# A change to a kernel

A Trainium2 kernel in raw Bass. Each change is traced through the code before it is run; then its result is given, and at the end why.

## The inputs

From the reference program:

~~~python
kernel_name = 'mk_prb_d1_jaxref_r4_5739b7'
~~~

The reference program's inputs, by name, type and shape:

~~~text
L0_attn_x: float32 [2, 4096, 256]
L0_attn_W_qkv: float32 [256, 768]
L0_attn_b_qkv: float32 [768]
L0_ffn_W_exp: float32 [256, 1024]
L0_ffn_b_exp: float32 [1024]
L0_ffn_up_weights: float32 [10, 512, 2, 2]
L0_ffn_up_bias: float32 [1024]
L0_ffn_down_weights: float32 [10, 512, 2, 2]
L0_ffn_W_con: float32 [1024, 256]
L0_ffn_b_con: float32 [256]
L0_ffn_down_bias: float32 [256]
~~~

## The kernel

This version passes the check below. Parts that the changes do not touch are left out, as marked.

~~~python
# ... lines 1 to 4 stand in the diff
BF16 = mybir.dt.bfloat16
F32R = mybir.dt.float32r
ALU = mybir.AluOpType
ACT = mybir.ActivationFunctionType
AX_X = mybir.AxisListType.X
P = 128
BANK = 512
EPS = 1e-5
HEADS = 16
class Chain:
    def __init__(self, engine, sem, done=0):
        self.engine, self.sem, self.done = engine, sem, done
    def __call__(self, instruction):
        self.done = self.done + 1
        instruction.then_inc(self.sem, 1)
        self.engine.wait_ge(self.sem, self.done)
def attention_and_butterfly_ffn(nc, x, w_qkv, b_qk_columns, b_v, w_exp, b_exp, up_planes, up_bias_columns, down_planes,
                                w_con_t, b_con, down_bias, out):
    B, N, D = x.shape
    HD = D // HEADS
    KD = D // P
    TILES = B * N // P
    CT = BANK // P
    CHUNKS = TILES // CT
    HID = w_exp.shape[1]
    HT = HID // P
    STAGES = up_planes.shape[0]
    PAIRS = HID // 2
    QB = 2048
    SUPER = B * N * HEADS // QB
    QG = QB // BANK
    QT = QB // P
    KT = N // P
# ... lines 38 to 56 stand in the diff
    out_tiles = out.rearrange("b (t p) d -> p (b t) d", p=P)
    with ExitStack() as ctx:
        before_ffn = ctx.enter_context(ExitStack())
        def sb(name, shape, dt=F32, until=ctx):
            return until.enter_context(nc.sbuf_tensor(name, shape, dt))
        def sem(name):
            return ctx.enter_context(nc.semaphore(name))
        psum = ctx.enter_context(nc.psum_tensor("psum", [P, 8, BANK], F32))
# ... lines 65 to 70 left out
        w_down_t = sb("w_down_t", [P, KD, HID])
        planes = sb("planes", [P, 2, 4, PAIRS], until=before_ffn)
# ... lines 73 to 78 stand in the diff
        wqkv = sb("wqkv", [P, KD, 3 * D], until=prepare)
        bqk = sb("bqk", [P, 2 * KD], until=prepare)
        bv = sb("bv", [P, D], until=prepare)
        btail = sb("btail", [P, 2, D], until=prepare)
        stats = sb("stats", [P, 2 * CT, 6], until=prepare)
        mv = sb("mv", [P, 2 * CT, 2], until=prepare)
        std = sb("std", [P, 2, CT], until=prepare)
        rstd = sb("rstd", [P, 2, CT], until=prepare)
        eps = sb("eps", [P, 1], until=prepare)
        wait_slot = sb("wait_slot", [P, 1], until=prepare)
        xn = sb("xn", [P, 2 * CT, D], until=prepare)
# ... lines 90 to 98 stand in the diff
                for first, part, copies in ((0, 0, 2), (2, 1, 1)):
                    src = q_dram[part:part + 1, rows, QB * half:QB * half + QB].to_broadcast([copies, HD, QB])
                    dst = q_rows[slot][lower + HD * first:lower + HD * (first + copies), :].bitcast(F32)
                    sp.dma_start(dst, src).then_inc(s_q[slot], 16)
        def load_k(sp, head, slot):
            rows = bass.ds(HD * head, HD)
            for half in range(2):
                for first, count in ((0, 2), (2, 1)):
# ... lines 107 to 112 stand in the diff
        s_x = [sem(f"x_loaded{n}") for n in range(2)]
        s_moments = sem("moments_done")
# ... lines 115 to 118 left out
        s_xt_ps = sem("xt_transposed")
        s_xt = sem("xt_copied")
# ... lines 121 to 126 stand in the diff
        s_v_out = [sem(f"v_stored{n}") for n in range(2)]
        s_xt_out = [sem(f"xt_stored{n}") for n in range(2)]
        def from_chunk(m):
# ... lines 130 to 143 stand in the diff
                nc.gpsimd.memset(ident[:, :], 0.0).then_inc(s_ident, 1)
# ... lines 145 to 153 left out
                nc.gpsimd.tensor_tensor(btail[:, 0, :], btail[:, 0, :], btail[:, 1, :], ALU.add).then_inc(s_res, 1)
# ... lines 155 to 161 left out
            def _(sp):
# ... lines 163 to 172 left out
                def step(c, i, p, before, left):
# ... lines 174 to 179 stand in the diff
                        sp.wait_ge(s_moments, 2 * CT * (c + 3))
                        sp.dma_start(y[:, bass.ds(CT * c + 4 * CT, CT), :],
                                     x_tiles[:, bass.ds(CT * c + 4 * CT, CT), :]).then_inc(s_x[p], 16)
                    b, of_row = c // (CHUNKS // B), c % (CHUNKS // B)
                    sp.wait_ge(s_xt, KD * c + KD)
                    sp.dma_start(xnt_dram[:, :, bass.ds(BANK * c, BANK)], xnt[:, KD * p:KD * p + KD, :]).then_inc(s_xt_out[p], 16)
                    for m in range(2 * KD):
                        sp.wait_ge(s_parts, 2 * KD * c + m + 1)
                        rows = bass.ds(D * b + P * (m % KD), P)
# ... lines 189 to 198 stand in the diff
                    act.wait_ge(s_moments, 2 * CT * c + 2 * CT)
# ... lines 200 to 205 left out
                for k in range(KD):
                    nc.scalar.copy(xnt[:, k, :], ps_xt[:, k, :]).then_inc(s_xt, 1)
                act.wait_ge(s_w, 16 * 5)
                def step(c, i, p, before, left):
                    def copy_next(q):
# ... lines 211 to 214 left out
                        for k in range(KD):
                            nc.scalar.copy(xnt[:, KD * q + k, :], ps_xt[:, k, :]).then_inc(s_xt, 1)
                    for m in range(2 * KD):
                        if m == KD and left > 1:
                            copy_next(1 - p)
                        act.wait_ge(s_qk_ps, 2 * KD * c + m + 1)
                        if before:
# ... lines 222 to 230 stand in the diff
                    return y[:, bass.ds(CT * c + t, 1), :].rearrange("p o d -> p (o d)")
# ... lines 232 to 255 left out
                def low_part(c, m):
                    dve.wait_ge(s_high, 2 * KD * c + m + 1)
                    high = in_chunk_order(m, parts[:, PARTS * m, :].bitcast(F32))
                    nc.vector.scalar_tensor_tensor(in_chunk_order(m, parts[:, PARTS * m + 1, :]), from_chunk(m),
                                                   bqk[:, m:m + 1], high, ALU.add, ALU.subtract).then_inc(s_parts, 1)
                def step(c, i, p, before, left):
                    if left > 2:
                        moments(c + 2, i + 1, p)
                    for m in range(KD):
# ... lines 265 to 272 stand in the diff
                        dve.wait_ge(s_v_ps, 2 * c + t + 1)
                        dst = v_sb[:, HEADS * p:HEADS * p + HEADS, 2 * HD * t:2 * HD * t + 2 * HD]
# ... lines 275 to 281 stand in the diff
                    pe.wait_ge(s_xn, CT * c + CT)
                    if not first:
                        pe.wait_ge(s_xt, KD * c)
                    for k in range(KD):
                        for t in range(CT):
                            last = nc.tensor.transpose(ps_xt[:, k, P * t:P * t + P],
                                                       xn[:, CT * p + t, P * k:P * k + P], ident[:, :])
                    last.then_inc(s_xt_ps, 1)
# ... lines 290 to 292 left out
                def step(c, i, p, before, left):
# ... lines 294 to 296 left out
                    for m in range(2 * KD):
# ... lines 298 to 302 left out
                        last.then_inc(s_qk_ps, 1)
                    if before:
                        pe.wait_ge(s_v, 2 * c)
                    for t in range(CT):
                        for k in range(KD):
                            last = nc.tensor.matmul(ps_v[:, t // 2, (t % 2) * D:(t % 2) * D + D],
                                                    xnt[:, KD * p + k, P * t:P * t + P],
# ... lines 310 to 361 stand in the diff
            for p in range(2):
                engine.wait_ge(s_v_out[p], 16 * CHUNKS // 2)
                engine.wait_ge(s_xt_out[p], 16 * CHUNKS // 2)
        with nc.Block() as block:
            @block.gpsimd
            def _(pool):
                wait_for_stores(pool)
                nc.gpsimd.memset(probs[0:MAX_PARTS, 0, :], 1.0).then_inc(s_ones, 1)
                ones = Chain(pool, s_set)
                ones(nc.gpsimd.memset(v_cols[:, :, HD:HD + 1], 1.0))
                ones(nc.gpsimd.memset(v_cols[:, :, HD + 1:VW], 0.0))
                chain = Chain(pool, s_fold)
                chain(nc.gpsimd.memset(w_up[:, 2, :], 0.0))
# ... lines 375 to 419 stand in the diff
                sp.wait_ge(s_ones, 1)
                for slot in range(2):
# ... lines 422 to 472 stand in the diff
                    nc.vector.tensor_copy(neg_parts[:, 0:QT], neg_max[:, :]).then_inc(s_fin, 1)
                def low_part(m):
# ... lines 475 to 628 stand in the diff
        xn_low = sb("xn_low", [P, 2 * KD, BANK], F32R)
        gelus = sb("gelus", [P, 2, BANK])
        hidden_high = sb("hidden_high", [P, HT, BANK], F32R)
        hidden_low = sb("hidden_low", [P, HT, BANK], F32R)
# ... lines 633 to 671 left out
                def step(c, p, more=True):
                    if more:
                        sp.wait_ge(s_xp, c + 1)
                        load(c + 2, p)
                    sp.wait_ge(s_d, c + 1)
                    tiles = bass.ds(CT * c, CT)
                    sp.dma_start(out_tiles[:, tiles, :], y[:, tiles, :]).then_inc(s_out, 16)
# ... lines 679 to 727 left out
                def step(c, i, p, first):
                    up(c, i, p, first)
                    down(c, p, first)
# ... lines 731 to 737 left out
                def step(c, i, p, first):
                    for m in range(HT):
                        act.wait_ge(s_h_ps, HT * c + m + 1)
                        if not first or m >= 2:
                            act.wait_ge(s_h_low, HT * c + m - 1)
                        nc.scalar.activation(gelus[:, m % 2, :], ps_h[:, m % 4, :], ACT.Gelu,
                                             bias=bias_up[:, 1, m:m + 1]).then_inc(s_h, 1)
                        act.wait_ge(s_h, HT * c + m + 1)
                        nc.scalar.copy(hidden_high[:, m, :], gelus[:, m % 2, :]).then_inc(s_h_high, 1)
# ... lines 747 to 776 left out
                def step(c, i, p, left):
                    for m in range(HT):
                        dve.wait_ge(s_h_high, HT * c + m + 1)
                        nc.vector.tensor_tensor(hidden_low[:, m, :], gelus[:, m % 2, :], hidden_high[:, m, :].bitcast(F32),
                                                ALU.subtract).then_inc(s_h_low, 1)
                    if left > 1:
                        split_xn(c + 1, i + p, 1 - p)
                    dve.wait_ge(s_d_ps, c + 1)
                    tiles = y[:, bass.ds(CT * c, CT), :]
                    nc.vector.tensor_tensor(tiles, ps_d[:, :, 0:D], tiles, ALU.add).then_inc(s_d, 1)
# ... lines 787 to 791 left out
def kernel(L0_attn_x, L0_attn_W_qkv, L0_attn_b_qkv, L0_ffn_W_exp, L0_ffn_b_exp, L0_ffn_up_weights, L0_ffn_up_bias,
# ... lines 793 to 800 left out
    D = L0_attn_x.shape[-1]
# ... lines 802 to 812 left out
    for name, a in data.items():
        a = np.ascontiguousarray(a)
        arrays[f"in_{name}"] = a
        args.append(nc.dram_tensor(f"in_{name}", a.shape, mybir.dt.from_np(a.dtype), kind="ExternalInput").ap())
# ... lines 817 to 821 left out
~~~

## The check

Each version is built for the chip and then run in the instruction-level simulator with its race detector on. The run must end, and the outputs must be finite and agree with the reference within bounds. A version can fail by a data race, a semaphore race, a deadlock, NaN or inf, wrong values, a read of memory that it has not written, or a refusal by the build. The simulator fills memory that was never written with NaN and refuses most reads of bytes that still belong to an earlier tile.

## Change 1, to the kernel above

~~~diff
--- before.py
+++ after.py
@@ -1,4 +1,5 @@
 from contextlib import ExitStack
+from itertools import accumulate
 import concourse.bass as bass
 from concourse import mybir
 F32 = mybir.dt.float32
@@ -38,19 +39,22 @@
     PARTS = 2
     ROWS = 3 * HD
     VW = 32
-    REGIONS = QT * N // (2 * BANK)
     MAX_PARTS = 2
     HALF_N = N // 2
     HALF_P = P // 2
     UNITS = KT // 2
     EXPS = QG * KT
-    ITEMS = REGIONS + 1
-    TURN_POS = 4
-    AHEAD = 14
-    BEHIND = 4
-    LEAD = 6
+    PIECES = N // BANK
+    TILES_ALL = SUPER * QT
+    UNITS_ALL = SUPER * UNITS
+    TURN_TILE = 2
+    AHEAD = QT + 5
+    COLUMNS = PIECES - 1
+    WEIGHT_OPS = 36
+    LOWEST = -3.4e38
     q_dram = nc.dram_tensor("q_parts", [PARTS, B * D, N], F32, kind="Internal").ap()
     k_dram = nc.dram_tensor("k_parts", [PARTS, B * D, N], F32, kind="Internal").ap()
+    diff_dram = nc.dram_tensor("k_difference_parts", [PARTS, B * D, BANK], F32, kind="Internal").ap()
     v_dram = nc.dram_tensor("v_columns", [B * HEADS, P, KT, HD], F32, kind="Internal").ap()
     xnt_dram = nc.dram_tensor("xn_transposed", [P, KD, B * N], F32, kind="Internal").ap()
     x_tiles = x.rearrange("b (t p) d -> p (b t) d", p=P)
@@ -73,6 +77,7 @@
         fold = sb("fold", [P, 3, PAIRS], until=before_ffn)
         q_rows = [sb("q_rows0", [P, QB], F32R, until=before_ffn)]
         k_rows = [sb("k_rows0", [P, HALF_N], F32R, until=before_ffn)]
+        k_diff = [sb("k_diff0", [P, BANK], F32R, until=before_ffn)]
         prepare = ctx.enter_context(ExitStack())
         def row(vector, n=P):
             return vector.rearrange("(a d) -> a d", a=1).to_broadcast([n, vector.shape[0]])
@@ -90,9 +95,11 @@
         xnt = sb("xnt", [P, 2 * KD, BANK], until=prepare)
         v_sb = sb("v_sb", [P, 2 * HEADS, CT * HD], until=prepare)
         parts = sb("parts", [P, 2 * KD * PARTS, BANK], F32R, until=prepare)
+        k_kept = sb("k_kept", [P, KD, BANK], until=prepare)
+        diff_parts = sb("diff_parts", [P, KD * PARTS, BANK], F32R, until=prepare)
         s_q = [sem(f"q_rows_loaded{n}") for n in range(4)]
         s_k = [sem(f"k_rows_loaded{n}") for n in range(2)]
-        LOADS = 4
+        LOADS, K_LOADS = 4, 6
         def load_q(sp, head, half, slot):
             rows = bass.ds(HD * head, HD)
             for lower in (0, HALF_P):
@@ -107,6 +114,10 @@
                     src = k_dram[0:count, rows, HALF_N * half:HALF_N * half + HALF_N]
                     lower = HALF_P * half + HD * first
                     sp.dma_start(k_rows[slot][lower:lower + HD * count, :].bitcast(F32), src).then_inc(s_k[slot], 16)
+            for first, count in ((0, 2), (2, 1)):
+                lower = HALF_P + HD * first
+                sp.dma_start(k_diff[slot][lower:lower + HD * count, :].bitcast(F32), diff_dram[0:count, rows, :])\
+                  .then_inc(s_k[slot], 16)
         ps_xt, ps_qk, ps_v = psum[:, 0:2, :], psum[:, 2:6, :], psum[:, 6:8, :]
         s_w = sem("weights_loaded")
         s_ident = sem("ident_made")
@@ -121,6 +132,11 @@
         s_qk_ps = sem("qk_multiplied")
         s_high = sem("high_part_done")
         s_parts = sem("parts_done")
+        s_kept = sem("k_kept")
+        s_diff = sem("k_difference_done")
+        s_diff_high = sem("k_difference_high_part")
+        s_diff_low = sem("k_difference_split")
+        s_diff_out = sem("k_difference_stored")
         s_v_ps = sem("v_multiplied")
         s_v = sem("v_done")
         s_parts_out = [sem(f"parts_stored{n}") for n in range(2 * KD)]
@@ -130,14 +146,11 @@
             return ps_qk[:, m, :].rearrange("p (k t) -> p k t", t=QT) if m < KD else ps_qk[:, m, :]
         def in_chunk_order(m, dst):
             return dst.rearrange("p (t k) -> p k t", t=QT) if m < KD else dst
-        def chunk_loop(engine, step):
-            for p in range(2):
-                step(p, 0, p, p, CHUNKS - p)
-            with engine.Fori(1, CHUNKS // 2 - 2) as i:
-                for p in range(2):
-                    step(2 * i + p, i, p, 2, CHUNKS)
-            for c in range(CHUNKS - 4, CHUNKS):
-                step(c, c // 2, c % 2, 2, CHUNKS - c)
+        def chunk_loop(step):
+            for c in range(CHUNKS):
+                step(c, c // 2, c % 2, min(c, 2), CHUNKS - c)
+        IN_ROW = CHUNKS // B
+        DIFF_FROM, DIFF_TO = IN_ROW - 2, IN_ROW - 1
         with nc.Block() as block:
             @block.gpsimd
             def _(pool):
@@ -174,6 +187,7 @@
                     if left == 4:
                         for m in range(2 * KD):
                             sp.wait_ge(s_parts_out[m], 16 * (CHUNKS // B))
+                        sp.wait_ge(s_diff_out, 16 * KD)
                         load_k(sp, 0, 0)
                         load_q(sp, 0, 0, 0)
                     if left > 4:
@@ -189,10 +203,16 @@
                         dst = (q_dram if m < KD else k_dram)[:, rows, bass.ds(BANK * of_row, BANK)]
                         sp.dma_start(dst.rearrange("n r k -> r n k"), parts[:, PARTS * m:PARTS * m + PARTS, :].bitcast(F32))\
                           .then_inc(s_parts_out[m], 16)
+                    if of_row == DIFF_TO:
+                        for k in range(KD):
+                            sp.wait_ge(s_diff_low, KD * b + k + 1)
+                            rows = bass.ds(D * b + P * k, P)
+                            sp.dma_start(diff_dram[:, rows, :].rearrange("n r k -> r n k"),
+                                         diff_parts[:, PARTS * k:PARTS * k + PARTS, :].bitcast(F32)).then_inc(s_diff_out, 16)
                     sp.wait_ge(s_v, 2 * c + 2)
                     dst = v_dram[bass.ds(HEADS * b, HEADS), :, bass.ds(CT * of_row, CT), :].rearrange("h p t d -> p h (t d)")
                     sp.dma_start(dst, v_sb[:, HEADS * p:HEADS * p + HEADS, :]).then_inc(s_v_out[p], 16)
-                chunk_loop(sp, step)
+                chunk_loop(step)
             @block.scalar
             def _(act):
                 def deviation(c, p):
@@ -222,9 +242,16 @@
                             act.wait_ge(s_parts_out[m], 16 * c)
                         nc.scalar.activation(in_chunk_order(m, parts[:, PARTS * m, :]), from_chunk(m),
                                              ACT.Identity, bias=bqk[:, m:m + 1]).then_inc(s_high, 1)
+                    b, of_row = c // IN_ROW, c % IN_ROW
+                    if of_row == DIFF_TO:
+                        for k in range(KD):
+                            act.wait_ge(s_diff, KD * b + k + 1)
+                            if b > 0:
+                                act.wait_ge(s_diff_out, 16 * KD * b)
+                            nc.scalar.copy(diff_parts[:, PARTS * k, :], k_kept[:, k, :]).then_inc(s_diff_high, 1)
                     if left > 2:
                         deviation(c + 2, p)
-                chunk_loop(act, step)
+                chunk_loop(step)
             @block.vector
             def _(dve):
                 def x_tile(c, t):
@@ -265,8 +292,22 @@
                         low_part(c, m)
                     if left > 2:
                         normalise(c + 2, p)
+                    b, of_row = c // IN_ROW, c % IN_ROW
                     for m in range(KD, 2 * KD):
+                        k = m - KD
+                        if of_row == DIFF_FROM:
+                            dve.wait_ge(s_qk_ps, 2 * KD * c + m + 1)
+                            nc.vector.tensor_copy(k_kept[:, k, :], ps_qk[:, m, :]).then_inc(s_kept, 1)
+                        if of_row == DIFF_TO:
+                            dve.wait_ge(s_qk_ps, 2 * KD * c + m + 1)
+                            dve.wait_ge(s_kept, KD * b + k + 1)
+                            nc.vector.tensor_tensor(k_kept[:, k, :], k_kept[:, k, :], ps_qk[:, m, :], ALU.subtract).then_inc(s_diff, 1)
                         low_part(c, m)
+                    if of_row == DIFF_TO:
+                        for k in range(KD):
+                            dve.wait_ge(s_diff_high, KD * b + k + 1)
+                            nc.vector.tensor_tensor(diff_parts[:, PARTS * k + 1, :], k_kept[:, k, :],
+                                                    diff_parts[:, PARTS * k, :].bitcast(F32), ALU.subtract).then_inc(s_diff_low, 1)
                     if before > 1:
                         dve.wait_ge(s_v_out[p], 16 * i)
                     for t in range(2):
@@ -275,7 +316,7 @@
                         nc.vector.tensor_tensor(dst.rearrange("p h (t d) -> p t h d", d=HD),
                                                 ps_v[:, t, :].rearrange("p (t h d) -> p t h d", t=2, d=HD), bv_pair, ALU.add)\
                           .then_inc(s_v, 1)
-                chunk_loop(dve, step)
+                chunk_loop(step)
             @block.tensor
             def _(pe):
                 def transposes(c, p, first=False):
@@ -310,52 +351,65 @@
                                                     wqkv[:, k, 2 * D:3 * D], start=(k == 0), stop=(k == KD - 1))
                         if t % 2:
                             last.then_inc(s_v_ps, 1)
-                chunk_loop(pe, step)
+                chunk_loop(step)
         prepare.close()
         probs = sb("probs", [P, 4, QG * BANK], until=before_ffn)
         v_cols = sb("v_cols", [P, 2 * KT, VW], until=before_ffn)
         q_rows += [sb(f"q_rows{n}", [P, QB], F32R, until=before_ffn) for n in range(1, 4)]
         k_rows += [sb("k_rows1", [P, HALF_N], F32R, until=before_ffn)]
+        k_diff += [sb("k_diff1", [P, BANK], F32R, until=before_ffn)]
         o_t = sb("o_t", [P, QT, VW], until=before_ffn)
-        maxima = sb("maxima", [P, 2, REGIONS], until=before_ffn)
+        maxima = sb("maxima", [P, 2, QT * COLUMNS], until=before_ffn)
         neg_max = sb("neg_max", [P, QT], until=before_ffn)
         neg_parts = sb("neg_parts", [P, MAX_PARTS * QT], BF16, until=before_ffn)
         neg_rows = sb("neg_rows", [MAX_PARTS * QT, P], F32R, until=before_ffn)
         recip = sb("recip", [P, QT], until=before_ffn)
-        ps_max = [psum[:, 0:2, :], psum[:, 2:4, :]]
-        ps_s = psum[:, 4:7, :]
+        spill = sb("spill", [P, 2, BANK], until=before_ffn)
+        merged = sb("merged", [P, BANK], BF16, until=before_ffn)
+        ps_s = psum[:, 0:4, :]
+        ps_max = psum[:, 4:7, :]
         ps_o = psum[:, 7, :]
-        def score_bank(c, e):
-            return (EXPS * c + e) % 3
-        def taken_back(c, e):
-            return 2 if c == 0 and e < 2 else 3
-        def item(m, pos):
-            return ITEMS * m + pos - 1
-        def slot_of(m, pos):
-            return (m + pos + 1) % 2
-        def region_at(pos):
-            return pos if pos < TURN_POS else pos - 1
+        PIECE = [(1, 0), (1, 1), (0, 0), (1, 2), (0, 1), (0, 2), (1, 3), (0, 3)]
+        DIFFERENCE, MERGED = 3, 6
+        SCORE = [(r // 2 % 2, 2 * (r // 4) + r % 2) for r in range(2 * QG)]
+        LAST_OF_HALF = [max(r for r in range(2 * QG) if SCORE[r][0] == h) for h in range(2)]
+        use_of, by_vector, by_scalar = {}, [], []
+        def use(what, vector):
+            use_of[what] = len(by_vector)
+            by_vector.append(int(vector))
+            by_scalar.append(int(not vector))
+        use((0, DIFFERENCE), False)
+        for n in range(TILES_ALL + TURN_TILE + 1):
+            if n % QT == TURN_TILE and n > QT:
+                use(("neg", n // QT - 1), True)
+            for j in range(PIECES if n < TILES_ALL else 0):
+                if j != DIFFERENCE:
+                    use((n, j), True)
+                elif n + 1 < TILES_ALL:
+                    use((n + 1, j), False)
+        vector_uses, scalar_uses = list(accumulate(by_vector)), list(accumulate(by_scalar))
+        def region(n):
+            return ps_max[:, n % 3, :]
         s_ones = sem("k_ones_made")
         s_ones_in = sem("k_ones_in_place")
         s_vc = [sem(f"v_cols_loaded{n}") for n in range(2)]
         s_set = sem("constants_set")
         s_region = sem("region_multiplied")
-        s_region_free = sem("region_slot_free")
+        s_region_free = sem("region_reduced")
+        s_diff_ps = sem("difference_multiplied")
+        s_spilled = sem("difference_rectified")
         s_fin = sem("maxima_finished")
         s_neg_in = sem("neg_rows_in_place")
         s_score = sem("scores_multiplied")
         s_exp = sem("exps_done")
         s_pv = sem("probs_used")
         s_o_free = sem("sums_transposed")
-        s_evac = sem("sums_taken")
+        s_recip = sem("sums_inverted")
+        s_evac = sem("sums_added")
         s_plane = [sem(f"planes_loaded{n}") for n in range(2)]
         s_wld = sem("ffn_weights_loaded")
         s_fold = sem("pool_chain")
         FIN = 3
-        EVAC = 3
-        def superblocks(engine, step):
-            for s in range(SUPER):
-                step(s, s % 4, s // 4, s >= SUPER - 4)
         def wait_for_stores(engine):
             for m in range(2 * KD):
                 engine.wait_ge(s_parts_out[m], 16 * CHUNKS)
@@ -375,45 +429,66 @@
                 pool.dma_start(w_up[:, 0:KD, :], w_exp.rearrange("(k p) n -> p k n", p=P)).then_inc(s_wld, 16)
                 pool.dma_start(w_up[0:1, 2, :], row(b_exp, 1)).then_inc(s_wld, 16)
                 pool.dma_start(w_down_t[:, :, :], w_con_t.rearrange("(k p) n -> p k n", p=P)).then_inc(s_wld, 16)
-                pool.wait_ge(s_wld, 48)
                 turns = [(w_up, 3, up_planes, s) for s in range(STAGES)]
                 turns += [(w_down_t, KD, down_planes, s) for s in reversed(range(STAGES))]
+                rows_of_turns = [(n, r) for n, turn in enumerate(turns) for r in range(turn[1])]
+                mult, add = ALU.mult, ALU.add
                 def load_planes(n):
                     _, _, src, s = turns[n]
                     flat = src[s].rearrange("a b k -> (a b k)")
                     pool.dma_start(planes[:, n % 2, :, :].rearrange("p a k -> p (a k)"), row(flat)).then_inc(s_plane[n % 2], 16)
+                def fold_weights(k):
+                    n, r = rows_of_turns[k // 6]
+                    w, _, _, s = turns[n]
+                    stride, down = 2 ** s, w is w_down_t
+                    pair = w[:, :, :].rearrange("p r (n two s) -> p r n two s", two=2, s=stride)
+                    a, b = pair[:, r, :, 0, :], pair[:, r, :, 1, :]
+                    def plane(to, of):
+                        index = 2 * of + to if down else 2 * to + of
+                        return planes[:, n % 2, index, :].rearrange("p (n s) -> p n s", s=stride)
+                    def tmp(q):
+                        return fold[:, q, :].rearrange("p (n s) -> p n s", s=stride)
+                    if k % 6 == 0:
+                        if r == 0:
+                            if n + 1 < len(turns):
+                                load_planes(n + 1)
+                            if n == 0:
+                                pool.wait_ge(s_wld, 48)
+                            pool.wait_ge(s_plane[n % 2], 16 * (n // 2 + 1))
+                        nc.gpsimd.tensor_tensor(tmp(0), a, plane(0, 0), mult).then_inc(s_fold, 1)
+                        chain.done += 1
+                    if k % 6 == 1:
+                        nc.gpsimd.tensor_tensor(tmp(1), b, plane(0, 1), mult).then_inc(s_fold, 1)
+                        chain.done += 1
+                    if k % 6 == 2:
+                        chain(nc.gpsimd.tensor_tensor(tmp(2), a, plane(1, 0), mult))
+                    if k % 6 == 3:
+                        chain(nc.gpsimd.tensor_tensor(a, tmp(0), tmp(1), add))
+                    if k % 6 == 4:
+                        chain(nc.gpsimd.tensor_tensor(tmp(0), b, plane(1, 1), mult))
+                    if k % 6 == 5:
+                        chain(nc.gpsimd.tensor_tensor(b, tmp(2), tmp(0), add))
+                def scale_and_add(s):
+                    pool.wait_ge(s_recip, s + 1)
+                    dims = o_t[:, :, 0:HD]
+                    chain(nc.gpsimd.tensor_tensor(dims, dims, recip[:, :].unsqueeze(2).to_broadcast([P, QT, HD]), ALU.mult))
+                    dst = y[:, s:s + 1, :].rearrange("p o (t d) -> p (o t) d", d=HD)
+                    nc.gpsimd.tensor_tensor(dst, dst, dims, ALU.add).then_inc(s_evac, 1)
                 load_planes(0)
-                for n, (w, rows, _, s) in enumerate(turns):
-                    if n + 1 < len(turns):
-                        load_planes(n + 1)
-                    pool.wait_ge(s_plane[n % 2], 16 * (n // 2 + 1))
-                    stride = 2 ** s
-                    pair = w[:, :, :].rearrange("p r (n two s) -> p r n two s", two=2, s=stride)
-                    down = w is w_down_t
-                    for r in range(rows):
-                        a, b = pair[:, r, :, 0, :], pair[:, r, :, 1, :]
-                        def plane(to, of):
-                            index = 2 * of + to if down else 2 * to + of
-                            return planes[:, n % 2, index, :].rearrange("p (n s) -> p n s", s=stride)
-                        def tmp(q):
-                            return fold[:, q, :].rearrange("p (n s) -> p n s", s=stride)
-                        mult, add = ALU.mult, ALU.add
-                        nc.gpsimd.tensor_tensor(tmp(0), a, plane(0, 0), mult).then_inc(s_fold, 1)
-                        nc.gpsimd.tensor_tensor(tmp(1), b, plane(0, 1), mult).then_inc(s_fold, 1)
-                        chain.done += 2
-                        chain(nc.gpsimd.tensor_tensor(tmp(2), a, plane(1, 0), mult))
-                        chain(nc.gpsimd.tensor_tensor(a, tmp(0), tmp(1), add))
-                        chain(nc.gpsimd.tensor_tensor(tmp(0), b, plane(1, 1), mult))
-                        chain(nc.gpsimd.tensor_tensor(b, tmp(2), tmp(0), add))
+                for s in range(SUPER):
+                    for k in range(WEIGHT_OPS * s, min(WEIGHT_OPS * s + WEIGHT_OPS, 6 * len(rows_of_turns))):
+                        fold_weights(k)
+                    scale_and_add(s)
+                pool.wait_ge(s_evac, SUPER)
             @block.sync
             def _(sp):
                 def load_v(n, slot):
                     src = v_dram[bass.ds(n, 1), :, :, :].rearrange("o p t d -> (o p) t d")
                     sp.dma_start(v_cols[:, KT * slot:KT * slot + KT, 0:HD], src).then_inc(s_vc[slot], 16)
-                def place_neg(n, slot, pos=TURN_POS):
-                    sp.wait_ge(s_region_free, item(n + 1, pos) + 3)
+                def place_neg(m):
+                    sp.wait_ge(s_region_free, vector_uses[use_of["neg", m]])
                     for lower in (0, HALF_P):
-                        dst = q_rows[slot][lower + ROWS:lower + ROWS + MAX_PARTS, :].bitcast(F32)
+                        dst = q_rows[m % 4][lower + ROWS:lower + ROWS + MAX_PARTS, :].bitcast(F32)
                         sp.dma_start(dst, neg_rows[:, :].bitcast(F32)).then_inc(s_neg_in, 16)
                 wait_for_stores(sp)
                 load_q(sp, 0, 1, 1)
@@ -422,51 +497,77 @@
                     for lower in (0, HALF_P):
                         dst = k_rows[slot][lower + ROWS:lower + ROWS + MAX_PARTS, :].bitcast(F32)
                         sp.dma_start(dst, probs[0:MAX_PARTS, 0, :]).then_inc(s_ones_in, 16)
+                sp.wait_ge(s_set, 2)
                 load_v(0, 0)
-                place_neg(0, 0)
-                def step(s, c, i, last):
-                    head = 2 * i + c // 2 + 1
-                    more = not (last and c >= 2)
-                    sp.wait_ge(s_exp, EXPS * s + 4)
+                place_neg(0)
+                for s in range(SUPER):
+                    head, more = s // 2 + 1, s + 2 < SUPER
+                    if s > 0:
+                        sp.wait_ge(s_exp, EXPS * s)
                     if more:
-                        load_q(sp, head, c % 2, (c + 2) % 4)
-                    if more and c % 2 == 0:
-                        load_k(sp, head, (c // 2 + 1) % 2)
-                        sp.wait_ge(s_pv, KT * s + 4)
-                        load_v(head, (c // 2 + 1) % 2)
-                    if not (last and c == 3):
-                        place_neg(s + 1, (c + 1) % 4, 0 if last and c == 2 else TURN_POS)
-                superblocks(sp, step)
+                        load_q(sp, head, s % 2, (s + 2) % 4)
+                    if more and s % 2 == 0:
+                        load_k(sp, head, head % 2)
+                        if s > 0:
+                            sp.wait_ge(s_pv, KT * s)
+                        load_v(head, head % 2)
+                    if s + 1 < SUPER:
+                        place_neg(s + 1)
                 sp.wait_ge(s_neg_in, 2 * 16 * SUPER)
+                sp.wait_ge(s_ones_in, 16 * 4)
                 for n in range(4):
                     sp.wait_ge(s_q[n], 16 * LOADS * SUPER // 4)
                 for n in range(2):
-                    sp.wait_ge(s_k[n], 16 * LOADS * SUPER // 4)
+                    sp.wait_ge(s_k[n], 16 * K_LOADS * SUPER // 4)
                     sp.wait_ge(s_vc[n], 16 * SUPER // 4)
             @block.scalar
             def _(act):
-                def step(s, c, i, last):
-                    for u in range(UNITS):
-                        for g in range(QG):
-                            for half in range(2):
-                                e = 2 * QG * u + 2 * g + half
-                                if g == 0:
-                                    act.wait_ge(s_pv, KT * s + 2 * u + half + 1)
-                                act.wait_ge(s_score, EXPS * s + e + 1)
-                                nc.scalar.activation(probs[:, (2 * u + half) % 4, BANK * g:BANK * g + BANK],
-                                                     ps_s[:, score_bank(c, e), :], ACT.Exp).then_inc(s_exp, 1)
-                superblocks(act, step)
+                def exp(u, r):
+                    half, g = SCORE[r]
+                    if g == 0 and u >= 2:
+                        act.wait_ge(s_pv, 2 * (u - 2) + half + 1)
+                    act.wait_ge(s_score, 2 * QG * u + r + 1)
+                    nc.scalar.activation(probs[:, 2 * (u % 2) + half, BANK * g:BANK * g + BANK],
+                                         ps_s[:, r % 4, :], ACT.Exp).then_inc(s_exp, 1)
+                def rectify(n):
+                    act.wait_ge(s_diff_ps, n + 1)
+                    if n >= 2:
+                        act.wait_ge(s_region_free, vector_uses[use_of[n - 2, MERGED]])
+                    nc.scalar.activation(spill[:, n % 2, :], region(use_of[n, DIFFERENCE]), ACT.Relu).then_inc(s_spilled, 1)
+                for n in range(AHEAD):
+                    rectify(n)
+                act.wait_ge(s_ones_in, 16 * 4)
+                for r in range(QG):
+                    exp(0, r)
+                rectify(AHEAD)
+                for r in range(QG, 2 * QG):
+                    exp(0, r)
+                for u in range(UNITS_ALL):
+                    if u + 1 < UNITS_ALL:
+                        for r in range(QG):
+                            exp(u + 1, r)
+                    if u + AHEAD + 1 < TILES_ALL:
+                        rectify(u + AHEAD + 1)
+                    if u + 1 < UNITS_ALL:
+                        for r in range(QG, 2 * QG):
+                            exp(u + 1, r)
             @block.vector
             def _(dve):
-                for n, (signal, count) in enumerate(((s_region_free, 2), (s_exp, 4), (s_pv, 4), (s_o_free, 1), (s_evac, 1))):
-                    nc.vector.memset(recip[:, n:n + 1], 0.0).then_inc(signal, count)
-                def reduce_region(n, number, slot, parity):
-                    dve.wait_ge(s_region, number + 1)
-                    nc.vector.tensor_reduce(maxima[:, parity, n:n + 1], ps_max[slot].rearrange("p a b -> p (a b)"),
-                                            axis=AX_X, op=ALU.max).then_inc(s_region_free, 1)
-                def negate(m, number, parity):
-                    dve.wait_ge(s_region_free, number + 3)
-                    nc.vector.tensor_reduce(neg_max[:, :], maxima[:, parity, :].rearrange("p (t r) -> p t r", t=QT),
+                def reduce_piece(n, j):
+                    use = use_of[n, j]
+                    column = COLUMNS * (n % QT) + j - (j > DIFFERENCE)
+                    largest = maxima[:, n // QT % 2, column:column + 1]
+                    if j == MERGED:
+                        dve.wait_ge(s_spilled, n + 1)
+                        dve.wait_ge(s_region, vector_uses[use])
+                        nc.vector.tensor_tensor_reduce(merged[:, :], region(use), spill[:, n % 2, :], 1.0, LOWEST,
+                                                       ALU.add, ALU.max, accum_out=largest).then_inc(s_region_free, 1)
+                    else:
+                        dve.wait_ge(s_region, vector_uses[use])
+                        nc.vector.tensor_reduce(largest, region(use), axis=AX_X, op=ALU.max).then_inc(s_region_free, 1)
+                def negate(m):
+                    dve.wait_ge(s_region_free, vector_uses[use_of[QT * m + QT - 1, PIECES - 1]])
+                    nc.vector.tensor_reduce(neg_max[:, :], maxima[:, m % 2, :].rearrange("p (t r) -> p t r", t=QT),
                                             axis=AX_X, op=ALU.max, negate=True).then_inc(s_fin, 1)
                 def high_part(m):
                     dve.wait_ge(s_fin, FIN * m + 1)
@@ -475,154 +576,130 @@
                     dve.wait_ge(s_fin, FIN * m + 2)
                     nc.vector.tensor_tensor(neg_parts[:, QT:2 * QT], neg_max[:, :], neg_parts[:, 0:QT],
                                             ALU.subtract).then_inc(s_fin, 1)
-                def copy_rows(m, number, slot, first=False):
-                    if not first:
+                def copy_rows(m):
+                    use = use_of["neg", m]
+                    if m > 0:
                         dve.wait_ge(s_neg_in, 2 * 16 * m)
-                    dve.wait_ge(s_region, number + 1)
-                    turned = ps_max[slot][0:MAX_PARTS * QT, 0, 0:P // 2].bitcast(BF16)
+                    dve.wait_ge(s_region, vector_uses[use])
+                    turned = region(use)[0:MAX_PARTS * QT, 0:P // 2].bitcast(BF16)
                     nc.vector.tensor_copy(neg_rows[:, :], turned).then_inc(s_region_free, 1)
-                def handle(m, even, pos, first=False):
-                    if pos == TURN_POS:
-                        copy_rows(m - 1, item(m, pos), slot_of(even, pos), first)
-                    else:
-                        reduce_region(region_at(pos), item(m, pos), slot_of(even, pos), even)
-                    if pos == 0:
-                        negate(m - 1, item(m, 0) - 1, 1 - even)
-                    if pos == 1:
-                        high_part(m - 1)
-                    if pos == 2:
-                        low_part(m - 1)
                 def turn(s):
-                    dve.wait_ge(s_pv, KT * s + KT + 4)
-                    dve.wait_ge(s_evac, EVAC * s + 1)
+                    dve.wait_ge(s_pv, KT * s + KT)
+                    if s > 0:
+                        dve.wait_ge(s_evac, s)
                     nc.vector.transpose(o_t[:, :, :].rearrange("p t v -> p (t v)"), ps_o).then_inc(s_o_free, 1)
                 def invert(s):
-                    dve.wait_ge(s_o_free, s + 2)
-                    nc.vector.reciprocal(recip[:, :], o_t[:, :, HD]).then_inc(s_evac, 1)
-                def scale(s):
-                    dve.wait_ge(s_evac, EVAC * s + 2)
-                    dims = o_t[:, :, 0:HD]
-                    nc.vector.tensor_tensor(dims, dims, recip[:, :].unsqueeze(2).to_broadcast([P, QT, HD]), ALU.mult)\
-                      .then_inc(s_evac, 1)
-                def add(s):
-                    dve.wait_ge(s_evac, EVAC * s + 3)
-                    dst = y[:, bass.ds(s, 1), :].rearrange("p o (t d) -> p (o t) d", d=HD)
-                    nc.vector.tensor_tensor(dst, dst, o_t[:, :, 0:HD], ALU.add).then_inc(s_evac, 1)
-                for n in range(REGIONS):
-                    reduce_region(n, n, n % 2, 0)
-                for pos in range(AHEAD + BEHIND):
-                    handle(1, 1, pos, first=True)
-                def step(s, c, i, last):
-                    for r in range(ITEMS):
-                        d, pos = divmod(AHEAD + BEHIND + r, ITEMS)
-                        to = c + 1 + d
-                        if not last or to < 4:
-                            handle(s + 1 + d, to % 2, pos)
-                        elif to == 4 and r == ITEMS - BEHIND - 2:
-                            m = SUPER - 1
-                            negate(m, item(SUPER, 0) - 1, 1)
-                            high_part(m)
-                            low_part(m)
-                            copy_rows(m, item(SUPER, 0), slot_of(0, 0))
-                        if r == ITEMS - BEHIND - 1:
-                            turn(s)
-                        if r == ITEMS - BEHIND:
-                            invert(s)
-                        if r == ITEMS - BEHIND + 1:
-                            scale(s)
-                        if r == ITEMS - BEHIND + 2:
-                            add(s)
-                superblocks(dve, step)
+                    dve.wait_ge(s_o_free, s + 1)
+                    nc.vector.reciprocal(recip[:, :], o_t[:, :, HD]).then_inc(s_recip, 1)
+                for n in range(TILES_ALL + AHEAD + 1):
+                    m, t = divmod(n, QT)
+                    s, u = divmod(n - AHEAD, QT)
+                    if m > 0 and t == TURN_TILE and m <= SUPER:
+                        copy_rows(m - 1)
+                    for j in range(PIECES):
+                        if n < TILES_ALL and j != DIFFERENCE:
+                            reduce_piece(n, j)
+                        if 0 < m <= SUPER and t == 1:
+                            if j == 1:
+                                negate(m - 1)
+                            if j == 2:
+                                high_part(m - 1)
+                            if j == 4:
+                                low_part(m - 1)
+                        if s > 0 and u == 0 and j == 1:
+                            invert(s - 1)
+                    if s >= 0 and u == QT - 1:
+                        turn(s)
             @block.tensor
             def _(pe):
-                def region_half(c, pos, slot, half):
-                    t, keys = region_at(pos) // 4, region_at(pos) % 4 * BANK
-                    lower = HALF_P * half
-                    return nc.tensor.matmul(ps_max[slot][:, half, :], q_rows[c][lower:lower + ROWS, P * t:P * t + P],
-                                            k_rows[c // 2][lower:lower + ROWS, keys:keys + BANK], start=True, stop=True)
-                def neg_to_rows(m, number, slot):
+                def free_region(use):
+                    if use >= 3 and by_vector[use - 3]:
+                        pe.wait_ge(s_region_free, vector_uses[use - 3])
+                    if use >= 3 and by_scalar[use - 3]:
+                        pe.wait_ge(s_spilled, scalar_uses[use - 3])
+                def piece(n, j):
+                    if j == DIFFERENCE:
+                        n += 1
+                    if n >= TILES_ALL:
+                        return
+                    m, t = divmod(n, QT)
+                    if t == 0 and j == DIFFERENCE:
+                        pe.wait_ge(s_q[m % 4], 16 * LOADS * (m // 4 + 1))
+                        pe.wait_ge(s_k[m // 2 % 2], 16 * K_LOADS * (m // 4 + 1))
+                    half, chunk = PIECE[j]
+                    lower, at = HALF_P * half, m // 2 % 2
+                    keys = k_diff[at] if j == DIFFERENCE else k_rows[at][:, BANK * chunk:BANK * chunk + BANK]
+                    free_region(use_of[n, j])
+                    nc.tensor.matmul(region(use_of[n, j]), q_rows[m % 4][lower:lower + ROWS, P * t:P * t + P],
+                                     keys[lower:lower + ROWS, :], start=True, stop=True)\
+                      .then_inc(s_diff_ps if j == DIFFERENCE else s_region, 1)
+                def neg_to_rows(m):
+                    use = use_of["neg", m]
                     pe.wait_ge(s_fin, FIN * (m + 1))
-                    pe.wait_ge(s_region_free, number + 1)
-                    turned = ps_max[slot][0:MAX_PARTS * QT, 0, 0:P // 2].bitcast(BF16)
+                    free_region(use)
+                    turned = region(use)[0:MAX_PARTS * QT, 0:P // 2].bitcast(BF16)
                     nc.tensor.transpose(turned, neg_parts[:, :], ident_bf[:, :]).then_inc(s_region, 1)
-                def score(s, c, e, first=False):
-                    u, g, half = e // (2 * QG), e // 2 % QG, e % 2
-                    if e == 0:
+                def score(u, r):
+                    if u >= UNITS_ALL:
+                        return
+                    s, e = u // UNITS, 2 * QG * u + r
+                    half, g = SCORE[r]
+                    if u % UNITS == 0 and r == 0:
                         pe.wait_ge(s_neg_in, 2 * 16 * (s + 1))
-                    if not first or e > 2:
-                        pe.wait_ge(s_exp, EXPS * s + e - taken_back(c, e) + 1 + 4)
-                    lower = HALF_P * half
-                    nc.tensor.matmul(ps_s[:, score_bank(c, e), :],
-                                     k_rows[c // 2][lower:lower + ROWS + MAX_PARTS, P * u:P * u + P],
-                                     q_rows[c][lower:lower + ROWS + MAX_PARTS, BANK * g:BANK * g + BANK],
+                    if e >= 4:
+                        pe.wait_ge(s_exp, e - 3)
+                    lower, key = HALF_P * half, P * (u % UNITS)
+                    nc.tensor.matmul(ps_s[:, r % 4, :], k_rows[s // 2 % 2][lower:lower + ROWS + MAX_PARTS, key:key + P],
+                                     q_rows[s % 4][lower:lower + ROWS + MAX_PARTS, BANK * g:BANK * g + BANK],
                                      start=True, stop=True).then_inc(s_score, 1)
-                def sums(s, c, u, half):
-                    if u == 0 and half == 0:
-                        pe.wait_ge(s_o_free, s + 1)
-                    pe.wait_ge(s_exp, EXPS * s + 2 * QG * u + 2 * QG - 1 + half + 4)
+                def sums(u, half):
+                    s, at = divmod(u, UNITS)
+                    head = s // 2
+                    if at == 0 and half == 0:
+                        if s > 0:
+                            pe.wait_ge(s_o_free, s)
+                        pe.wait_ge(s_vc[head % 2], 16 * (head // 2 + 1))
+                    pe.wait_ge(s_exp, 2 * QG * u + LAST_OF_HALF[half] + 1)
                     for g in range(QG):
-                        last = nc.tensor.matmul(ps_o[VW * g:VW * g + VW, :], v_cols[:, KT * (c // 2) + UNITS * half + u, :],
-                                                probs[:, (2 * u + half) % 4, BANK * g:BANK * g + BANK],
-                                                start=(u == 0 and half == 0), stop=(u == UNITS - 1 and half == 1))
+                        last = nc.tensor.matmul(ps_o[VW * g:VW * g + VW, :], v_cols[:, KT * (head % 2) + UNITS * half + at, :],
+                                                probs[:, 2 * (u % 2) + half, BANK * g:BANK * g + BANK],
+                                                start=(at == 0 and half == 0), stop=(at == UNITS - 1 and half == 1))
                     last.then_inc(s_pv, 1)
-                pe.wait_ge(s_k[0], 16 * LOADS)
-                pe.wait_ge(s_q[0], 16 * LOADS)
-                for n in range(REGIONS):
-                    pe.wait_ge(s_region_free, n + 1)
-                    pos = n if n < TURN_POS else n + 1
-                    region_half(0, pos, n % 2, 0)
-                    region_half(0, pos, n % 2, 1).then_inc(s_region, 1)
-                pe.wait_ge(s_q[1], 16 * LOADS)
-                for pos in range(AHEAD):
-                    number, slot = item(1, pos), slot_of(1, pos)
-                    if pos == TURN_POS:
-                        neg_to_rows(0, number, slot)
-                    else:
-                        pe.wait_ge(s_region_free, number + 1)
-                        region_half(1, pos, slot, 0)
-                        region_half(1, pos, slot, 1).then_inc(s_region, 1)
-                    if pos == AHEAD - 4:
+                piece(-1, DIFFERENCE)
+                for n in range(AHEAD):
+                    if n == QT + TURN_TILE:
+                        neg_to_rows(0)
+                    for j in range(PIECES):
+                        piece(n, j)
+                    if n == AHEAD - 2:
                         pe.wait_ge(s_ones_in, 16 * 4)
-                        for e in range(3):
-                            score(0, 0, e, first=True)
+                        for r in range(QG):
+                            score(0, r)
+                for r in range(QG, 2 * QG):
+                    score(0, r)
                 pe.wait_ge(s_set, 2)
-                for e in range(3, LEAD):
-                    score(0, 0, e, first=True)
-                def step(s, c, i, last):
-                    if c % 2 == 0:
-                        pe.wait_ge(s_vc[c // 2], 16 * (i + 1))
-                    done = 0
-                    for k in range(REGIONS):
-                        d, pos = divmod(AHEAD + done, ITEMS)
-                        to = c + 1 + d
-                        if pos == TURN_POS and not (last and to >= 4):
-                            neg_to_rows(s + d, item(s + 1 + d, pos), slot_of(to, pos))
-                            done += 1
-                            pos += 1
-                        if last and to == 4 and k == REGIONS - 6:
-                            neg_to_rows(SUPER - 1, item(SUPER, 0), slot_of(0, 0))
-                        region = not (last and to >= 4)
-                        done += 1
-                        e = 2 * k + LEAD
-                        s1, c1, e1 = (s, c, e) if e < EXPS else (s + 1, (c + 1) % 4, e - EXPS)
-                        more = e < EXPS or not (last and c == 3)
-                        if more:
-                            score(s1, c1, e1)
-                        if region:
-                            if d == 1 and pos == 0:
-                                pe.wait_ge(s_q[to % 4], 16 * LOADS * (i + 1 + to // 4))
-                                pe.wait_ge(s_k[to // 2 % 2], 16 * LOADS * (i + 1 + to // 4))
-                            number, slot = item(s + 1 + d, pos), slot_of(to, pos)
-                            pe.wait_ge(s_region_free, number + 1)
-                            region_half(to % 4, pos, slot, 1)
-                            region_half(to % 4, pos, slot, 0).then_inc(s_region, 1)
-                        if more:
-                            score(s1, c1, e1 + 1)
-                        if k % 4 == 1:
-                            sums(s, c, k // 4, 0)
-                        if k % 4 == 3:
-                            sums(s, c, k // 4, 1)
-                superblocks(pe, step)
+                for u in range(UNITS_ALL):
+                    n = u + AHEAD
+                    if n % QT == TURN_TILE and n // QT <= SUPER:
+                        neg_to_rows(n // QT - 1)
+                    piece(n, 0)
+                    score(u + 1, 0)
+                    piece(n, 1)
+                    score(u + 1, 1)
+                    score(u + 1, 2)
+                    piece(n, 2)
+                    score(u + 1, 3)
+                    sums(u, 0)
+                    piece(n, 3)
+                    piece(n, 4)
+                    score(u + 1, 4)
+                    score(u + 1, 5)
+                    piece(n, 5)
+                    score(u + 1, 6)
+                    score(u + 1, 7)
+                    piece(n, 6)
+                    piece(n, 7)
+                    sums(u, 1)
         before_ffn.close()
         xnt2 = sb("xnt2", [P, 2 * KD, BANK])
         xn_high = sb("xn_high", [P, 2 * KD, BANK], F32R)
~~~

### Trace

1. Hunks in order.
- Import `accumulate`; new constants `PIECES`, `AHEAD = QT + 5`, `COLUMNS`; new DRAM `diff_dram`.
- `k_diff` rows, `k_kept`, `diff_parts` in SBUF; `K_LOADS = 6`; `load_k` gains two loads.
- Five semaphores, `s_kept` to `s_diff_out`; `chunk_loop` is unrolled.
- SP: a wait on `s_diff_out` at `left == 4`, and difference stores. ACT: copies into `diff_parts`. DVE: `k_kept` copy, subtract, low part.
- Attention: scores on PSUM banks 0-3, maxima on banks 4-6 as three regions, sums on bank 7; `spill`, `merged`; new semaphores; Pool takes scale and add.
- SP, ACT, DVE and PE loops of the second block are rewritten.

2. Shapes. `ps_v` columns `(t % 2) * D` in a 512 bank give D = 256, HD = 16, KD = 2. `QB * half` with half 0 and 1 gives N = 4096, so PIECES = 8, QT = 16, UNITS = 16. The input shape [2, 4096, 256] gives B = 2, hence CHUNKS = 16 and SUPER = 64. `DIFF_FROM, DIFF_TO` = 6, 7.

3. Does the trick compute the maximum? `k_kept` becomes chunk 6 minus chunk 7, and the bias cancels. `PIECE[6] = (1, 3)` is chunk 7. Then relu(q·(k6−k7)) + q·k7 = max(q·k6, q·k7). `DIFFERENCE` replaces chunk 6, which is `(1, 2)`; it reads `k_diff` at `lower = 64`, where `load_k` puts it. The values agree.

4. Is the unrolled loop the same as the old one? `step(c, c // 2, c % 2, min(c, 2), CHUNKS - c)` gives before = 0, 1, 2, and left = 16 down to 1. The trips match.

5. `k_kept` and `diff_parts` in the first block. At c = 6 DVE copies. At c = 7 it waits `s_kept >= k + 1`, subtracts and increments `s_diff`; ACT waits on that, copies and increments `s_diff_high`; DVE waits and writes the low part; SP waits `s_diff_low` and stores. At c = 15 ACT first waits `s_diff_out >= 32`, which covers both stores of c = 7. Reuse of `diff_parts` for the second batch is closed by that line.

6. What orders the new PSUM reads? `nc.vector.tensor_copy(k_kept[:, k, :], ps_qk[:, m, :])` waits only on `s_qk_ps`. ACT's `nc.scalar.activation(... from_chunk(m) ...)` on the same bank m also waits on `s_qk_ps`, and only `low_part`, which comes afterwards, waits on `s_high`. So at c = 6, 7, 14 and 15 DVE and ACT may read one bank together. The Trainium skill's PSUM page says two different engines on one bank and quadrant collide, reads against reads included. The subtract at c = 7 is in the same position. This is a possible bank conflict. Whether the detector counts two reads is not shown.

7. Who waits for the difference stores of c = 15? They raise `s_diff_out` from 32 to 64. Waits on it: `sp.wait_ge(s_diff_out, 16 * KD)` = 32 at c = 12, and ACT's `16 * KD * b` = 32 at b = 1. `wait_for_stores` names `s_parts_out`, `s_v_out` and `s_xt_out` only. Nothing printed waits for 64.

8. Who touches those bytes next? In DRAM, `load_k` of head 16, issued at s = 30, reads `diff_dram` rows 256 onward, which the c = 15 stores write. Both are SP DMAs, but the DMA page says two DMAs on one queue are not ordered and asks for the completion semaphore.
In SBUF, `prepare` before `diff_parts` holds 6144 + 16 + 1024 + 2048 + about 330 + 8192·3 + 16384 + 4096, near 54.6 KB, and `diff_parts` runs to about 62.8 KB. If the freed space is reused in order, `probs` takes 32768, `v_cols` 8192, and `q_rows1..3` run from 40960 to 65536, so `q_rows2` and `q_rows3` cover `diff_parts`. `load_q(sp, head, 0, 2)` at s = 0 overwrites it without a completion wait on the stores that read it.

9. Could another wait imply completion? The v store issued after them on SP signals `s_v_out[1]`, which is waited at 128. The DMA page describes the semaphore write as strongly ordered behind earlier writes of the same SDMA engine, so on silicon a 16-engine store may cover it. The same page denies FIFO completion per issuing engine and gives the semaphore as the ordering an author has. Whether the detector counts that is not shown.

10. Region order. Each PE use waits on the use three earlier, through `vector_uses` or `scalar_uses`. PE issues neg at n = 18, then pieces, as `use_of` counts them; DVE follows the same order with `copy_rows` before `reduce_piece`. The last neg, m = 63, is at n = 1026: within range(1027) for the uses, u = 1005 on PE, and within 1046 on DVE. The counts close.

11. Deadlock. PE puts out scores 0-3 of unit 0 after n = 19; ACT has rectified 0..20, and difference 20 was issued in n = 19. Then come exps 0-3, `rectify(21)` from `piece(20, 3)`, and scores 4-7, which wait `s_exp >= 1..4`. In the middle, `piece(u + 21, 3)` feeds `rectify(u + 22)` after exps 0-3 of unit u + 1, the order that ACT follows. `neg_to_rows(m)` is at u = 16m − 3, before the scores of m at u = 16m − 1. At the end, `invert(63)` is at n = 1045, the last trip. No cycle appears.

12. Loads. `load_k` makes 4 + 2 = 6 DMAs, matching `K_LOADS`; slot waits 96·(m // 4 + 1) match heads 0, 2 and so on. SP waits `s_exp >= 128 s` before overwriting slot `(s + 2) % 4`, last used by s − 2. `spill` reuse waits for the merge of n − 2. Closed.

13. Pool. `scale_and_add` waits `s_recip >= s + 1`; `turn` waits `s_evac >= s` before rewriting `o_t`. The folds need no more than 36 operations a trip over 64 trips. All operands are in SBUF, legal for Pool.

14. Operands and space. `tensor_tensor_reduce` has one PSUM input, `spill` in SBUF, and an F32 `accum_out` with a BF16 `merged`. Whether the builder accepts that mix is not shown. Attention buffers grow by about 9.4 KiB including `k_diff`; lines 65 to 70 are left out, so no total can be formed.

15. Ranking. The missing `s_diff_out >= 64` wait stands on every schedule and may leave both the `q_rows` overwrite and the later `diff_dram` read unordered; the shared `ps_qk` bank read is met earlier if two reads are counted. Both would be unordered accesses. The forecast is a data race, with the chance that queue order is accepted as ordering.

Verdict before the run: it fails with a data race (chance of passing: 30 in 100).

### Result

The version deadlocked.

~~~text
DeadlockException: Deadlock detected!
simulate(): machine quiescent with 24 timeline(s) still parked — deadlock:
  Core 0: ACT waits for DVE, DVE waits for ACT.
  The program has branches, so an instruction said to be still to come may never run.
  Core 0: ACT is stuck at I-495 (TensorCopy, kernel.py:251): k_difference_done (Sem121) is 0 and must be >= 1. DVE I-947 (TensorTensor, kernel.py:304) would add 1, but comes 7 instructions after I-938, where DVE is stuck; 3 more instructions would add to it.
  Core 0: DVE is stuck at I-938 (EventSemaphore, just before kernel.py:273): std_done (Sem111) is 9 and must be >= 10. ACT I-499 (Activation, kernel.py:220) would add 1, but comes 2 instructions aft
~~~

## Trying a fix

ACT is parked before a copy until `k_difference_done` reaches 1; DVE is parked before `std_done` reaches 10. This is c = 7: ACT waits on `s_diff` before `deviation(c + 2, p)`, the step's last call. DVE runs `normalise(c + 2, p)`, likely the tenth `std_done` wait, before the subtraction that raises `s_diff`. Nine deviations, chunks 0 to 8, are done; chunk 9's stands behind ACT's wait. The change's ACT hunk put its wait ahead of `deviation`. The message is cut after that pair.

A repair must run `deviation` first, its old place directly after the activations; DVE's order can then stay. At c = 15 no deviation remains. Separately, the missing final `s_diff_out` wait of step 7 is mended in `wait_for_stores`, since no later wait counts the second batch.

~~~diff
--- before.py
+++ after.py
@@ -243,4 +243,6 @@
                         nc.scalar.activation(in_chunk_order(m, parts[:, PARTS * m, :]), from_chunk(m),
                                              ACT.Identity, bias=bqk[:, m:m + 1]).then_inc(s_high, 1)
+                    if left > 2:
+                        deviation(c + 2, p)
                     b, of_row = c // IN_ROW, c % IN_ROW
                     if of_row == DIFF_TO:
@@ -250,6 +252,4 @@
                                 act.wait_ge(s_diff_out, 16 * KD * b)
                             nc.scalar.copy(diff_parts[:, PARTS * k, :], k_kept[:, k, :]).then_inc(s_diff_high, 1)
-                    if left > 2:
-                        deviation(c + 2, p)
                 chunk_loop(step)
             @block.vector
@@ -412,4 +412,5 @@
         FIN = 3
         def wait_for_stores(engine):
+            engine.wait_ge(s_diff_out, 16 * KD * B)
             for m in range(2 * KD):
                 engine.wait_ge(s_parts_out[m], 16 * CHUNKS)
~~~

DVE issues `moments(9)` before `normalise(9)`, so ACT can finish `deviation(9)` and raise `std_done` to 10; DVE then reaches the subtraction and ACT's copy follows. Two batches of two stores bring `s_diff_out` to exactly 64, so the added wait can end. No buffer grows. The main risk is the attention block, which may not have been reached yet, and the shared `ps_qk` bank reads of step 6. A pass is more likely than not. Chance of passing: 73 in 100.

The patched version failed with a data race.

~~~text
PsumBankConflict: PSUM bank conflict (core 0): Activation READ(psum) and the earlier DVE READ(psum) both use PSUM bank 4, partitions 0-31, and nothing orders them: the earlier instruction is DVE instruction #317 and engine Activation is only synchronized with DVE instructions through #312. Two engines may not access one 2048-byte PSUM bank within the same 32-partition quadrant at the same time, reads included and whether or not their bytes overlap (here partitions 0-127 on DVE and 0-127 on Activation): the bank is one single-ported RAM per partition and the hardware does not arbitrate. On trn2 the NEFF runs to completion and NRT reports TRAINIUM_NC_ERROR_TYPE_PSUM_COLLISION (NRT_EXEC_COMPLETED_WITH_ERR, code 1004), a colliding read can return corrupted data and a colliding Activation or DVE write is mostly dropped; measured for every pairing of a PE write, an Activation read or write and a DVE read or write in one block, clean across quadrants and across banks. Order the two with a semaphore wait, or put them on different banks. (neuron-cc's scheduler fences such pairs, in a pass con
~~~

### A second try, on top of the first

The first fault is gone: the deadlock no longer shows, and the run meets a PSUM bank conflict that it hid, the one trace step 6 described. Bank 4 is `ps_qk[:, 2, :]`, since `ps_qk` starts at bank 2; so m = 2, k = 0. The DVE read #317 is likely the `tensor_copy` into `k_kept` at c = 6, the first use of `DIFF_FROM`, and ACT's read is the `from_chunk(m)` activation. Both wait for `s_qk_ps`; `low_part`, with its `s_high` wait, comes after the copy. A repair must put DVE's read behind ACT's read of that bank: `s_high` at 2 * KD * c + m + 1 counts exactly that activation and itself follows `s_qk_ps`. The `DIFF_TO` subtraction has the same slip and gets the same wait. The message's tail is cut.

~~~diff
--- before.py
+++ after.py
@@ -297,8 +297,8 @@
                         k = m - KD
                         if of_row == DIFF_FROM:
-                            dve.wait_ge(s_qk_ps, 2 * KD * c + m + 1)
+                            dve.wait_ge(s_high, 2 * KD * c + m + 1)
                             nc.vector.tensor_copy(k_kept[:, k, :], ps_qk[:, m, :]).then_inc(s_kept, 1)
                         if of_row == DIFF_TO:
-                            dve.wait_ge(s_qk_ps, 2 * KD * c + m + 1)
+                            dve.wait_ge(s_high, 2 * KD * c + m + 1)
                             dve.wait_ge(s_kept, KD * b + k + 1)
                             nc.vector.tensor_tensor(k_kept[:, k, :], k_kept[:, k, :], ps_qk[:, m, :], ALU.subtract).then_inc(s_diff, 1)
~~~

DVE now reads each bank only after ACT's activation there has ended, and ACT reaches those activations before any wait on `s_diff`, so no cycle arises. `low_part` already needed the same count, so no new event is demanded. The three region banks of the attention block each pass through PE before their next reader. The remaining risk is a further fault in that block, which no message has yet shown to have run. A pass is more likely. Chance of passing: 77 in 100.

The patched version passed the check.

The pass confirms both repairs together: `deviation` ahead of ACT's wait, and `s_high` before both DVE reads; it was not run on a chip. They cure both faults and keep the change, giving up only DVE's read beside ACT's.

Both patched versions hold the added `s_diff_out` wait, so their runs do not test it alone. "A repair must" is false twice: `normalise` could follow the subtractions, and ACT could wait for DVE's read if `normalise` came after that read. The body of `normalise` is left out; that the `std_done` wait is inside it is inferred, but the first message shows that wait ahead of the subtraction. On that reading the second try's "at c = 6" is wrong: the copy there already follows ACT's activations, and c = 14 is the first step where it does not.

## Why change 1 failed

An in-order engine may not wait for an event that its partner raises only after work that the engine itself issues later; each stream here runs in program order. Before the change, `deviation` also ended ACT's step, but nothing printed ahead of it there waited for DVE work behind `normalise` in the same step.

The second fault has another rule: two engines may not read one PSUM bank and quadrant unordered. Before the change DVE's only printed reads of `ps_qk` were those of `low_part`, behind `s_high`.

A chip would hang too (not run): the Trainium skill's hang page lists an unsatisfiable set of semaphore waits as a cause, and its PSUM page calls the ScalarE and VectorE queues strict FIFO.

The trace in hindsight. Step 5 went wrong. It followed "At c = 7 it waits `s_kept >= k + 1`, subtracts", said of DVE, as if nothing stood in front. The printed context has `normalise(c + 2, p)` before that loop, and the ACT hunk ends with `deviation(c + 2, p)` after the new waits. The names `std` and `deviation` pointed to the dependence. Step 11 looked for a deadlock only in the second block.

Step 6 has the right rule, and the first try's run settles what it left open: the checker counts two reads. It is wrong to name c = 6 and 7. There DVE's read stands behind `normalise(c + 2, p)`, and so behind a `deviation` that ACT issues after its activations of the same step. At c = 14 and 15 `left` is 2 and 1, neither call is made, and nothing printed orders the two reads. These steps come after c = 7, so the deadlock hid the conflict.

Steps 7 to 9 are right that no printed wait counts `s_diff_out` to 64, but no run reported a race over those stores, and the patched version adds the wait, so its pass does not tell whether the check needs it. Step 15's forecast of a data race missed the first result. By the Trainium skill's DMA page the later v store covers these stores on the chip: both have 128 outermost, so both use the same 16 engines, and a semaphore write lands after every earlier write of its engine.

To carry over. When a change makes one in-order engine wait for another in the middle of a step, list what the other engine must pass before its increment, and check that none of it needs work that the first engine issues after the new wait.
